# A change to a kernel

A Trainium2 kernel in raw Bass. Each change is traced through the code before it is run; then its result is given, and at the end why.

## The inputs

From the reference program:

~~~python
kernel_name = 'mk_audio_tower_d1_tok_audfeat1024_r4_37e0f7'
~~~

The reference program's inputs, by name, type and shape:

~~~text
x: float32 [32, 375, 256]
L0_tok_h0: float32 [8]
L0_attn_W_qkv: float32 [768, 256]
L0_ffn_w1: float32 [256, 1024]
L0_ffn_b1: float32 [1024]
L0_ffn_w2: float32 [1024, 256]
L0_ffn_b2: float32 [256]
~~~

## The kernel

This version passes the check below. Parts that the changes do not touch are left out, as marked.

~~~python
from contextlib import ExitStack
import numpy as np
import concourse.bass as bass
from concourse import mybir
F32 = mybir.dt.float32
F32R = mybir.dt.float32r
I32 = mybir.dt.int32
ALU = mybir.AluOpType
ACT = mybir.ActivationFunctionType
AX = mybir.AxisListType
P = 128
TAPS = 8
BLOCKS, BLOCK, LANE = 4, 25, 32
PACK = BLOCKS * BLOCK
GROUP = 4
COLS = GROUP * PACK
QUANT = 256.0
SEG = 64
ROUND_Q = 1.5 * 2.0 ** 23 / QUANT
ONE_PART = 15.9
class Group:
    def __init__(self, pairs, rest):
        self.rest = rest
        self.par = rest % 2
# ... lines 25 to 27 left out
    def __add__(self, d):
        return Group(self.pairs, self.rest + d)
def after(eng, sem, count):
    if not isinstance(count, int) or count > 0:
        eng.wait_ge(sem, count)
def audio_layer(nc, x, h0, w_qkv, w1, b1, w2, b2, out):
    B, N, D = x.shape
    NOUT = out.shape[1]
    FF = w1.shape[1]
    DC, FC = D // P, FF // P
    HALF = FC // 2
    NG = B // GROUP
    SCALE = float(D) ** -0.5
    EPS = 1e-5
# ... lines 42 to 45 left out
    MID = 2 * BLOCK + TAPS - 2
# ... lines 47 to 51 left out
    SECOND = band_at[2] + x_rows[3]
    BAND = SECOND + LANE
# ... lines 54 to 56 left out
    with ExitStack() as ctx:
        def sb(name, shape, dt=F32):
            return ctx.enter_context(nc.sbuf_tensor(name, shape, dt))
        def sem(name):
            return ctx.enter_context(nc.semaphore(name))
        ident = sb("ident", [P, P])
        taps = sb("taps", [MID, TAPS])
        offset = sb("offset", [MID, BAND])
        bands = sb("bands", [MID, BAND])
        lowpass = sb("lowpass", [P, 3, LANE])
        qk_h, qk_l = sb("qk_h", [P, DC, D], F32R), sb("qk_l", [P, DC, D], F32R)
        wv_h, wv_l = sb("wv_h", [P, DC, D], F32R), sb("wv_l", [P, DC, D], F32R)
# ... lines 69 to 75 left out
        eps = sb("eps", [P, GROUP])
        minus_half = sb("minus_half", [P, GROUP])
        next_seg = sb("next_seg", [P, 1])
        round_q = sb("round_q", [P, 1])
        column = sb("column", [P, 1])
        b1_row = sb("b1_row", [1, FF])
        bound = sb("bound", [1, 4])
        large = sb("large", [1, 1], I32)
        xs = sb("xs", [P, BLOCKS, GROUP, D])
        y = sb("y", [P, GROUP, D])
        stats = sb("stats", [P, GROUP, 6])
        moments = sb("moments", [P, GROUP, 2])
        vareps = sb("vareps", [P, GROUP])
        rstd = sb("rstd", [P, GROUP])
        xn = sb("xn", [P, 2, GROUP, D])
        x1_h, x1_l = sb("x1_h", [P, DC, COLS], F32R), sb("x1_l", [P, DC, COLS], F32R)
        x2_h, x2_l = sb("x2_h", [P, DC, COLS], F32R), sb("x2_l", [P, DC, COLS], F32R)
# ... lines 93 to 98 left out
        rinv = sb("rinv", [P, GROUP])
        probs_t = sb("probs_t", [NOUT, GROUP, P])
        h1 = sb("h1", [P, 2, GROUP, D])
# ... lines 102 to 107 left out
        def raw(tile, chunks, n):
            return tile[:, :, :, :].bitcast(F32).rearrange("p q c n -> p (q c n)")[:, 0:chunks * n].rearrange(
                "p (c n) -> p c n", c=chunks)
        w1_raw, w1_sq, w2_raw, wqkv_raw = raw(g1, DC, FF), raw(kq, DC, FF), raw(g0, FC, D), raw(seg, 3 * DC, D)
        placed = raw(kq, TAPS, BAND)[0:MID, :, :]
        psA = ctx.enter_context(nc.psum_tensor("psA", [P, GROUP, D], F32))
        psB = ctx.enter_context(nc.psum_tensor("psB", [P, 2, 512], F32))
        psC = ctx.enter_context(nc.psum_tensor("psC", [P, 2, 512], F32))
        psH = ctx.enter_context(nc.psum_tensor("psH", [P, 2, 512], F32))
        tokens_B = psB[:, :, :].rearrange("p a (b d) -> p (a b) d", d=D)
        def packed(ap):
            return ap.rearrange("p c (k l) -> p (c k) l", l=LANE)[:, :, 0:BLOCK]
        cleared = sem("cleared"); consts = sem("consts"); small_in = sem("small_in"); h0_in = sem("h0_in")
# ... lines 121 to 123 left out
        qk_split = sem("qk_split"); wv_split = sem("wv_split"); w1_split = sem("w1_split"); b_made = sem("b_made")
        w2_split = sem("w2_split"); w1_squared = sem("w1_squared"); norms_mm = sem("norms_mm")
        bound_done = sem("bound_done"); large_ready = sem("large_ready")
        b1_mm = sem("b1_mm"); b1_made = sem("b1_made")
        x_in = sem("x_in"); conv_done = sem("conv_done"); y_ready = sem("y_ready")
        bn_done = sem("bn_done"); moments_ready = sem("moments_ready"); vareps_done = sem("vareps_done")
        rstd_ready = sem("rstd_ready"); xn_ready = sem("xn_ready"); xt_done = sem("xt_done")
        xh_ready = sem("xh_ready"); xl_ready = sem("xl_ready")
        t_done = sem("t_done"); v_done = sem("v_done"); th_ready = sem("th_ready"); tl_ready = sem("tl_ready")
        v_ready = sem("v_ready"); s_done = sem("s_done"); top_done = sem("top_done"); mtop_ready = sem("mtop_ready")
        p_ready = sem("p_ready"); rinv_ready = sem("rinv_ready"); pt_done = sem("pt_done"); pt_ready = sem("pt_ready")
# ... lines 135 to 139 left out
        block = ctx.enter_context(nc.Block())
        def run(eng, iteration):
            def straight(i):
                iteration(Group(0, i), *(0 <= i + d < NG for d in (2, 1, 0, -1)))
            for i in (-2, -1, 0):
                straight(i)
            with eng.Fori(0, (NG - 3) // 2) as r:
                iteration(Group(r, 1), True, True, True, True)
                iteration(Group(r, 2), True, True, True, True)
            for i in range(1 + (NG - 3) // 2 * 2, NG + 1):
                straight(i)
# ... lines 151 to 172 left out
            def iteration(k, loads, stores):
                if loads:
                    load(k + 3)
                if stores:
                    store(k + -1)
# ... lines 178 to 187 left out
        def _(pool):
# ... lines 189 to 207 left out
            nc.gpsimd.memset(eps[:, :], EPS)
            nc.gpsimd.memset(minus_half[:, :], -0.5).then_inc(consts, 1)
            pool.wait_ge(consts, 2)
            for tile in (t_h, t_l, gl_h, gl_l):
                last = nc.gpsimd.memset(tile[:, :, :].bitcast(F32), 0.0)
            last.then_inc(cleared, 1)
            def inverse_std(n):
                after(pool, moments_ready, n + 1)
                after(pool, xn_ready, n)
                nc.gpsimd.tensor_tensor(vareps[:, :], moments[:, :, 1], eps[:, :], ALU.add).then_inc(vareps_done, 1)
                pool.wait_ge(vareps_done, n + 1)
                nc.gpsimd.tensor_tensor(rstd[:, :], vareps[:, :], minus_half[:, :], ALU.pow).then_inc(rstd_ready, 1)
            inverse_std(0)
            inverse_std(1)
            with pool.Fori(1, NG) as g:
                inverse_std(2 * g)
                inverse_std(2 * g + 1)
        @block.scalar
        def _(act):
            def copy(dst, src, scale=1.0):
                return nc.scalar.activation(dst, src, ACT.Copy, scale=scale)
            act.wait_ge(lowpass_mm, 1)
            for v, j in enumerate(band_of):
                last = copy(lowpass[0:x_rows[j], v, :], psC[0:x_rows[j], 0, v * LANE:(v + 1) * LANE])
            last.then_inc(lowpass_made, 1)
            def weights():
                act.wait_ge(qk_mm, 1)
                copy(qk_h[:, :, :], psB[:, :, 0:D]).then_inc(qk_split, 1)
                act.wait_ge(wv_mm, 1)
                copy(wv_h[:, :, :], psH[:, 0, :].rearrange("p (c d) -> p c d", c=DC)).then_inc(wv_split, 1)
                act.wait_ge(b1_mm, 1)
                copy(b1_q[:, :], psH[:, 1, 0:FC], QUANT).then_inc(b1_made, 1)
            def ff_weights():
                act.wait_ge(w1_in, 16)
                nc.scalar.activation(w1_sq, w1_raw, ACT.Square).then_inc(w1_squared, 1)
                copy(w1_h[:, :, :], w1_raw).then_inc(w1_split, 1)
                act.wait_ge(w2_in, 16)
                copy(w2_h[:, :, :], w2_raw).then_inc(w2_split, 1)
                act.wait_ge(w1_split, 2)
                act.wait_ge(w2_split, 2)
                act.wait_ge(norms_mm, 1)
                act.wait_ge(b1_made, 1)
                act.wait_ge(cleared, 3)
                act.wait_ge(large_ready, 1)
                return act.value_load(large[0:1, 0:1], min_val=0, max_val=1)
            def copy_y(n):
                act.wait_ge(conv_done, n.n + 1)
                after(act, h1_ready, n.n)
                copy(y[:, :, :], psA[:, :, :]).then_inc(y_ready, 1)
            def split_x(g, n, dst, src):
                act.wait_ge(xt_done, 2 * g.n + n + 1)
                if n == 0:
                    after(act, s_done, g.n)
                else:
                    after(act, h_done, FC * g.n)
                copy(dst[:, :, :].rearrange("p c (k l) -> p (c k) l", l=BLOCK), packed(src)).then_inc(xh_ready, 1)
            def split_t(f):
                act.wait_ge(t_done, f.n + 1)
                copy(t_h[:, :, :].rearrange("p c (k l) -> p c k l", l=LANE)[:, :, :, 0:BLOCK],
                     psC[:, :, 0:COLS].rearrange("p c (k l) -> p c k l", l=BLOCK)).then_inc(th_ready, 1)
            def copy_v(f):
                act.wait_ge(v_done, f.n + 1)
                after(act, pv_done, f.n)
                copy(vs[:, :, :], tokens_B[0:PACK, :, :]).then_inc(v_ready, 1)
            def softmax(f):
                act.wait_ge(mtop_ready, f.n + 1)
                after(act, pt_done, f.n)
                after(act, rinv_ready, f.n)
                for b in range(GROUP):
                    last = nc.scalar.activation(probs[:, b, 0:NOUT], psC[:, 0, b * P:b * P + NOUT], ACT.Exp,
                                                bias=minus_top[:, b:b + 1], scale=SCALE,
                                                accum_out=rowsum[:, b:b + 1])
                last.then_inc(p_ready, 1)
            def copy_p(f):
                act.wait_ge(pt_done, f.n + 1)
                after(act, pv_done, f.n)
                copy(probs_t[:, :, :], psC[0:NOUT, 1, :].rearrange("p (b n) -> p b n", b=GROUP)).then_inc(pt_ready, 1)
            def quantize(k, c):
                q = c // HALF
                act.wait_ge(h_done, FC * k.n + c + 1)
                if c % HALF == 0:
                    after(act, g_ready, 2 * k.n + q - 1)
                nc.scalar.activation(kq[:, q, c % HALF, :], psH[:, c % 2, 0:COLS], ACT.Identity,
                                     bias=b1_q[:, c:c + 1], scale=QUANT).then_inc(k_ready, 1)
            def gelu_starts(k, q):
                act.wait_ge(seg_ready, 2 * k.n + q + 1)
                nc.scalar.activation(g0[:, q, :, :], seg[:, q, :, :], ACT.Gelu, scale=1.0 / QUANT)
            def gelu_ends(k, q):
                nc.scalar.activation(g1[:, q, :, :], seg[:, q, :, :], ACT.Gelu, bias=next_seg[:, 0:1],
                                     scale=1.0 / QUANT).then_inc(gelu_done, 1)
            def unquantize(k, q, large_act):
                with act.If(large_act < 1):
                    act.wait_ge(m_ready, 2 * k.n + q + 1)
                    copy(gl_h[:, q * HALF:(q + 1) * HALF, :].rearrange("p c (k l) -> p (c k) l", l=LANE)[:, :, 0:BLOCK],
                         kq[:, q, :, :].rearrange("p c (k l) -> p (c k) l", l=BLOCK), 1.0 / QUANT).then_inc(g_ready, 1)
            def round_out(e, p):
                act.wait_ge(fo_done, GROUP * e.n + 2 * p + 2)
                if p == 0:
                    act.wait_ge(o_free[e.par], 16 * BLOCKS * e.half + 1)
                nc.scalar.activation(o[:, e.par, 2 * p:2 * p + 2, :], tokens_B[:, 2 * p:2 * p + 2, :],
                                     ACT.Identity, bias=round_q[:, 0:1]).then_inc(q_ready, 1)
            large_act = [None]
            def iteration(k, pre, attn, up, down):
                n, f, e = k + 2, k + 1, k + -1
                if up:
                    split_x(k, 1, x2_h, psC[:, :, :])
                if attn:
                    split_x(f, 0, x1_h, psB[:, :, :])
                if down:
                    gelu_starts(e, 1)
                if attn:
                    split_t(f)
                if up:
                    quantize(k, 0)
                if down:
                    gelu_ends(e, 1)
                if attn:
                    copy_v(f)
                if up:
                    quantize(k, 1)
                if down:
                    unquantize(e, 1, large_act[0])
                if up:
                    quantize(k, 2)
                if attn:
                    softmax(f)
                if up:
                    quantize(k, 3)
                if down:
                    round_out(e, 0)
                if attn:
                    copy_p(f)
                if up:
                    gelu_starts(k, 0)
                if down:
                    round_out(e, 1)
                if up:
                    gelu_ends(k, 0)
                    for c in range(HALF, FC):
                        quantize(k, c)
                    unquantize(k, 0, large_act[0])
                if pre:
                    copy_y(n)
                if isinstance(k.n, int) and k.n == -2:
                    weights()
                if isinstance(k.n, int) and k.n == -1:
                    large_act[0] = ff_weights()
            run(act, iteration)
        @block.vector
        def _(dve):
            nc.vector.memset(ones[:, :].bitcast(F32), 1.0)
            nc.vector.memset(column[:, :], 1.0)
            nc.vector.memset(next_seg[:, :], SEG / QUANT)
            nc.vector.memset(round_q[:, :], ROUND_Q).then_inc(b_made, 1)
            dve.wait_ge(h0_in, 16)
            dve.wait_ge(offsets_made, 1)
# ... lines 364 to 370 left out
            def split_lo(lo, src, hi):
                return nc.vector.tensor_tensor(lo, src, hi, ALU.subtract)
            def weights():
                dve.wait_ge(qk_split, 1)
                split_lo(qk_l[:, :, :], psB[:, :, 0:D], qk_h[:, :, :].bitcast(F32)).then_inc(qk_split, 1)
                dve.wait_ge(wv_split, 1)
                split_lo(wv_l[:, :, :], psH[:, 0, :].rearrange("p (c d) -> p c d", c=DC),
                         wv_h[:, :, :].bitcast(F32)).then_inc(wv_split, 1)
            def ff_weights():
                dve.wait_ge(small_in, 48)
                nc.vector.tensor_copy(b2_h[:, :], b2_s[:, :]).then_inc(b_made, 1)
                dve.wait_ge(b_made, 2)
                split_lo(b2_l[:, :], b2_s[:, :], b2_h[:, :].bitcast(F32)).then_inc(b_made, 1)
                dve.wait_ge(w1_split, 1)
                split_lo(w1_l[:, :, :], w1_raw, w1_h[:, :, :].bitcast(F32)).then_inc(w1_split, 1)
                dve.wait_ge(w2_split, 1)
                split_lo(w2_l[:, :, :], w2_raw, w2_h[:, :, :].bitcast(F32)).then_inc(w2_split, 1)
                dve.wait_ge(norms_mm, 1)
                nc.vector.tensor_reduce(bound[:, 0:1], psH[0:1, :, :], AX.XY, ALU.max)
                nc.vector.tensor_reduce(bound[:, 1:2], b1_row[:, :], AX.X, ALU.max,
                                        apply_absolute_value=True).then_inc(bound_done, 1)
                dve.wait_ge(bound_done, 1)
                nc.vector.tensor_scalar(bound[:, 2:3], bound[:, 1:2], -1.0, ONE_PART, ALU.mult,
                                        ALU.add).then_inc(bound_done, 1)
                dve.wait_ge(bound_done, 2)
                nc.vector.tensor_scalar(bound[:, 3:4], bound[:, 2:3], 0.0, bound[:, 2:3], ALU.max,
                                        ALU.mult).then_inc(bound_done, 1)
                dve.wait_ge(bound_done, 3)
                nc.vector.tensor_scalar(large[:, :], bound[:, 0:1], float(D), bound[:, 3:4], ALU.mult,
                                        ALU.is_ge).then_inc(large_ready, 1)
                dve.wait_ge(large_ready, 1)
                dve.wait_ge(cleared, 3)
                return dve.value_load(large[0:1, 0:1], min_val=0, max_val=1)
            def layer_norm(g, n, src):
                after(dve, moments_ready, 2 * g.n + n)
                for b in range(GROUP):
                    last = nc.vector.bn_stats(stats[:, b, :], src[:, b, :])
                last.then_inc(bn_done, 1)
                dve.wait_ge(bn_done, 2 * g.n + n + 1)
                after(dve, xn_ready, 2 * g.n + n)
                dve.nop(nofuse=True)
                for b in range(GROUP):
                    last = nc.vector.bn_aggr(moments[:, b, :], stats[:, b, :])
                last.then_inc(moments_ready, 1)
            def normalize(g, n, src):
                dve.wait_ge(rstd_ready, 2 * g.n + n + 1)
                after(dve, xt_done, 2 * g.n + n - 1)
                for b in range(GROUP):
                    last = nc.vector.tensor_scalar(xn[:, n, b, :], src[:, b, :], moments[:, b, 0:1],
                                                   rstd[:, b:b + 1], ALU.subtract, ALU.mult)
                last.then_inc(xn_ready, 1)
            def split_x(g, n, lo, src, hi):
                dve.wait_ge(xh_ready, 2 * g.n + n + 1)
                split_lo(lo[:, :, :].rearrange("p c (k l) -> p (c k) l", l=BLOCK), packed(src),
                         hi[:, :, :].bitcast(F32).rearrange("p c (k l) -> p (c k) l", l=BLOCK)).then_inc(xl_ready, 1)
            def split_t(f):
                dve.wait_ge(th_ready, f.n + 1)
                split_lo(t_l[:, :, :].rearrange("p c (k l) -> p c k l", l=LANE)[:, :, :, 0:BLOCK],
                         psC[:, :, 0:COLS].rearrange("p c (k l) -> p c k l", l=BLOCK),
                         t_h[:, :, :].bitcast(F32).rearrange("p c (k l) -> p c k l", l=LANE)[:, :, :, 0:BLOCK]
                         ).then_inc(tl_ready, 1)
            def row_tops(f):
                dve.wait_ge(s_done, f.n + 1)
                after(dve, mtop_ready, f.n)
                nc.vector.tensor_reduce(top[:, :], psC[:, 0, :].rearrange("p (b n) -> p b n", b=GROUP)[:, :, 0:NOUT],
                                        AX.X, ALU.max).then_inc(top_done, 1)
                dve.wait_ge(top_done, f.n + 1)
                after(dve, p_ready, f.n)
                nc.vector.tensor_scalar(minus_top[:, :], top[:, :], -SCALE, None, ALU.mult).then_inc(mtop_ready, 1)
            def inverse_sums(f):
                dve.wait_ge(p_ready, f.n + 1)
                after(dve, h1_ready, f.n)
                nc.vector.reciprocal(rinv[:, :], rowsum[:, :]).then_inc(rinv_ready, 1)
            def residual(f):
                dve.wait_ge(rinv_ready, f.n + 1)
                dve.wait_ge(pv_done, f.n + 1)
                after(dve, fin_ready, 2 * (f.n - 1))
                for b in range(GROUP):
                    last = nc.vector.scalar_tensor_tensor(out=h1[:, f.par, b, :], in0=psA[:, b, :],
                                                          scalar=rinv[:, b:b + 1], in1=y[:, b, :],
                                                          op0=ALU.mult, op1=ALU.add)
                last.then_inc(h1_ready, 1)
            def segments(k, q):
                dve.wait_ge(k_ready, FC * k.n + (q + 1) * HALF)
                nc.vector.tensor_scalar(seg[:, q, :, :], kq[:, q, :, :], -SEG, None,
                                        ALU.bitwise_and).then_inc(seg_ready, 1)
                dve.wait_ge(seg_ready, 2 * k.n + q + 1)
                nc.vector.tensor_scalar(kq[:, q, :, :], kq[:, q, :, :], SEG - 1, None,
                                        ALU.bitwise_and).then_inc(rest_done, 1)
            def slopes(k, q):
                dve.wait_ge(gelu_done, 2 * k.n + q + 1)
                nc.vector.tensor_tensor(g1[:, q, :, :], g1[:, q, :, :], g0[:, q, :, :],
                                        ALU.subtract).then_inc(slope_done, 1)
            def rises(k, q):
                dve.wait_ge(rest_done, 2 * k.n + q + 1)
                dve.wait_ge(slope_done, 2 * k.n + q + 1)
                nc.vector.scalar_tensor_tensor(out=g1[:, q, :, :], in0=kq[:, q, :, :], scalar=QUANT / SEG,
                                               in1=g1[:, q, :, :], op0=ALU.mult, op1=ALU.mult).then_inc(line_done, 1)
            def lines(k, q):
                dve.wait_ge(line_done, 2 * k.n + q + 1)
                nc.vector.scalar_tensor_tensor(out=kq[:, q, :, :], in0=g0[:, q, :, :], scalar=QUANT,
                                               in1=g1[:, q, :, :], op0=ALU.mult, op1=ALU.add).then_inc(m_ready, 1)
            def two_parts(k, q, large_dve):
                def half(gl):
                    return gl[:, q * HALF:(q + 1) * HALF, :].rearrange("p c (k l) -> p (c k) l", l=LANE)[:, :, 0:BLOCK]
                quanta = kq[:, q, :, :].rearrange("p c (k l) -> p (c k) l", l=BLOCK)
                with dve.If(large_dve > 0):
                    dve.wait_ge(m_ready, 2 * k.n + q + 1)
                    nc.vector.tensor_scalar(half(gl_h), quanta, 1.0 / QUANT, None, ALU.mult).then_inc(part_done, 1)
                    dve.wait_ge(part_done, 2 * k.n + q + 1)
                    nc.vector.scalar_tensor_tensor(out=half(gl_l), in0=quanta, scalar=1.0 / QUANT,
                                                   in1=half(gl_h).bitcast(F32), op0=ALU.mult,
                                                   op1=ALU.subtract).then_inc(g_ready, 1)
            def finish(e, p):
                dve.wait_ge(q_ready, 2 * e.n + p + 1)
                two = slice(2 * p, 2 * p + 2)
                nc.vector.scalar_tensor_tensor(out=o[:, e.par, two, :], in0=o[:, e.par, two, :], scalar=-ROUND_Q,
                                               in1=h1[:, e.par, two, :], op0=ALU.add,
                                               op1=ALU.add).then_inc(fin_ready, 1)
            large_dve = [None]
            def iteration(k, pre, attn, up, down):
                n, f, e = k + 2, k + 1, k + -1
                if up:
                    split_x(k, 1, x2_l, psC[:, :, :], x2_h)
                if attn:
                    split_x(f, 0, x1_l, psB[:, :, :], x1_h)
                if attn:
                    split_t(f)
                if down:
                    slopes(e, 1)
                    rises(e, 1)
                if attn:
                    row_tops(f)
                if down:
                    lines(e, 1)
                    two_parts(e, 1, large_dve[0])
                if up:
                    segments(k, 0)
                if attn:
                    inverse_sums(f)
                if down:
                    finish(e, 0)
                    finish(e, 1)
                if up:
                    slopes(k, 0)
                if attn:
                    residual(f)
                    dve.wait_ge(h1_ready, f.n + 1)
                    layer_norm(f, 1, h1[:, f.par, :, :])
                if up:
                    rises(k, 0)
                if attn:
                    normalize(f, 1, h1[:, f.par, :, :])
                if up:
                    lines(k, 0)
                    two_parts(k, 0, large_dve[0])
                    segments(k, 1)
                if pre:
                    dve.wait_ge(y_ready, n.n + 1)
                    layer_norm(n, 0, y)
                    normalize(n, 0, y)
                if isinstance(k.n, int) and k.n == -2:
                    weights()
                if isinstance(k.n, int) and k.n == -1:
                    large_dve[0] = ff_weights()
            run(dve, iteration)
        @block.tensor
        def _(pe):
# ... lines 539 to 544 left out
            pe.wait_ge(lowpass_made, 1)
            def weights():
                pe.wait_ge(qkv_in, 16)
                pe.wait_ge(consts, 1)
                for d in range(DC):
                    for c in range(DC):
                        last = nc.tensor.matmul(psB[:, d, 0:D], wqkv_raw[:, c, d * P:(d + 1) * P],
                                                wqkv_raw[:, DC + c, :], start=(c == 0), stop=(c == DC - 1))
                last.then_inc(qk_mm, 1)
                for d in range(DC):
                    for c in range(DC):
                        last = nc.tensor.transpose(psH[:, 0, d * D + c * P:d * D + (c + 1) * P],
                                                   wqkv_raw[:, 2 * DC + c, d * P:(d + 1) * P], ident[:, :])
                last.then_inc(wv_mm, 1)
                pe.wait_ge(small_in, 48)
                nc.tensor.transpose(psH[:, 1, 0:FC], b1_s[:, :], ident[0:FC, 0:FC]).then_inc(b1_mm, 1)
            def column_norms():
                pe.wait_ge(w1_squared, 1)
                pe.wait_ge(wv_split, 2)
                pe.wait_ge(b1_made, 1)
                for n in range(2):
                    for c in range(DC):
                        last = nc.tensor.matmul(psH[0:1, n, :], column[:, :], w1_sq[:, c, n * 512:(n + 1) * 512],
                                                start=(c == 0), stop=(c == DC - 1))
                last.then_inc(norms_mm, 1)
            def three_pass(dst, lhs, rhs):
                terms = [(c, a, b) for c in range(DC) for a, b in ((0, 0), (0, 1), (1, 0))]
                for n, (c, a, b) in enumerate(terms):
                    last = nc.tensor.matmul(dst, lhs(a, c), rhs(b, c), start=(n == 0), stop=(n == len(terms) - 1))
                return last
            x1, x2, t = (x1_h, x1_l), (x2_h, x2_l), (t_h, t_l)
            qk, wv, w1s = (qk_h, qk_l), (wv_h, wv_l), (w1_h, w1_l)
            def low_pass(n):
                pe.wait_ge(x_in, 16 * BLOCKS * (n.n + 1))
                after(pe, h1_ready, n.n)
                for b in range(0, GROUP, 2):
                    for j in range(BLOCKS):
                        K = x_rows[j]
                        last = nc.tensor.matmul(psA[LANE * j:LANE * (j + 1), b:b + 2, :],
                                                lowpass[0:K, variant[j], :], xs[0:K, j, b:b + 2, :],
                                                start=True, stop=True)
                last.then_inc(conv_done, 1)
            def transposes(g, n, dst):
                pe.wait_ge(xn_ready, 2 * g.n + n + 1)
                for b in range(GROUP):
                    for d in range(DC):
                        last = nc.tensor.transpose(dst[:, d, b * P:(b + 1) * P], xn[:, n, b, d * P:(d + 1) * P],
                                                   ident[:, :])
                last.then_inc(xt_done, 1)
            def queries_values(f):
                pe.wait_ge(xl_ready, 2 * f.n + 1)
                for d in range(DC):
                    last = three_pass(psC[:, d, 0:COLS], lambda a, c: qk[a][:, c, d * P:(d + 1) * P],
                                      lambda a, c: x1[a][:, c, :])
                last.then_inc(t_done, 1)
                for b in range(GROUP):
                    last = three_pass(tokens_B[0:PACK, b, :], lambda a, c: x1[a][:, c, b * PACK:(b + 1) * PACK],
                                      lambda a, c: wv[a][:, c, :])
                last.then_inc(v_done, 1)
            def scores(f):
                pe.wait_ge(tl_ready, f.n + 1)
                for b in range(GROUP):
                    last = three_pass(psC[:, 0, b * P:b * P + PACK], lambda a, c: t[a][:, c, b * P:(b + 1) * P],
                                      lambda a, c: x1[a][:, c, b * PACK:(b + 1) * PACK])
                last.then_inc(s_done, 1)
            def transpose_p(f):
                pe.wait_ge(p_ready, f.n + 1)
                for b in range(GROUP):
                    last = nc.tensor.transpose(psC[0:NOUT, 1, b * P:(b + 1) * P], probs[:, b, 0:NOUT], ident[:, :])
                last.then_inc(pt_done, 1)
            def attend(f):
                pe.wait_ge(pt_ready, f.n + 1)
                pe.wait_ge(v_ready, f.n + 1)
                pe.wait_ge(y_ready, f.n + 1)
                for b in range(GROUP):
                    last = nc.tensor.matmul(psA[:, b, :], probs_t[:, b, :], vs[0:NOUT, b, :], start=True, stop=True)
                last.then_inc(pv_done, 1)
            def up_chunk(k, c):
                if c == 0:
                    pe.wait_ge(xl_ready, 2 * k.n + 2)
                after(pe, k_ready, FC * k.n + c - 1)
                three_pass(psH[:, c % 2, 0:COLS], lambda a, d: w1s[a][:, d, c * P:(c + 1) * P],
                           lambda a, d: x2[a][:, d, :]).then_inc(h_done, 1)
            def down_seq(e, b, v_read, large_pe):
                if b == 0:
                    pe.wait_ge(g_ready, 2 * e.n + 2)
                    if v_read is not None:
                        pe.wait_ge(v_ready, v_read)
                    else:
                        after(pe, q_ready, 2 * e.n)
                dst = tokens_B[:, b, :]
                for c in range(FC):
                    for w in (w2_h, w2_l):
                        nc.tensor.matmul(dst, gl_h[:, c, b * P:(b + 1) * P], w[:, c, :],
                                         start=(c == 0 and w is w2_h), stop=False)
                with pe.If(large_pe > 0):
                    for c in range(FC):
                        nc.tensor.matmul(dst, gl_l[:, c, b * P:(b + 1) * P], w2_h[:, c, :], start=False, stop=False)
                nc.tensor.matmul(dst, ones[:, :], b2_h[:, :], start=False, stop=False)
                nc.tensor.matmul(dst, ones[:, :], b2_l[:, :], start=False, stop=True).then_inc(fo_done, 1)
            large_pe = [None]
            def iteration(k, pre, attn, up, down):
                n, f, e = k + 2, k + 1, k + -1
                v_read = f.n + 1 if attn else None
                if attn:
                    if isinstance(f.n, int) and f.n == 0:
                        pe.wait_ge(qk_split, 2)
                        pe.wait_ge(wv_split, 2)
                    after(pe, v_ready, f.n)
                    transposes(f, 0, psB)
                if up:
                    if isinstance(k.n, int) and k.n == 0:
                        pe.wait_ge(w1_split, 2)
                        pe.wait_ge(w2_split, 2)
                        pe.wait_ge(b_made, 3)
                        pe.wait_ge(large_ready, 1)
                        large_pe[0] = pe.value_load(large[0:1, 0:1], min_val=0, max_val=1)
                    up_chunk(k, 0)
                    up_chunk(k, 1)
                if attn:
                    if isinstance(f.n, int) and f.n == 0:
                        pe.wait_ge(cleared, 3)
                    queries_values(f)
                    scores(f)
                if up:
                    up_chunk(k, 2)
                    up_chunk(k, 3)
                if down:
                    down_seq(e, 0, v_read, large_pe[0])
                    down_seq(e, 1, v_read, large_pe[0])
                if attn:
                    transpose_p(f)
                if down:
                    down_seq(e, 2, v_read, large_pe[0])
                    down_seq(e, 3, v_read, large_pe[0])
                if attn:
                    attend(f)
                if up:
                    for c in range(HALF, FC):
                        up_chunk(k, c)
                if pre:
                    low_pass(n)
                if attn:
                    transposes(f, 1, psC)
                if isinstance(k.n, int) and k.n == -2:
                    weights()
                if isinstance(k.n, int) and k.n == -1:
                    column_norms()
            run(pe, iteration)
_INS = ["x", "L0_tok_h0", "L0_attn_W_qkv", "L0_ffn_w1", "L0_ffn_b1", "L0_ffn_w2", "L0_ffn_b2"]
_OUT = (32, 99, 256)
def kernel(**inputs):
# ... lines 697 to 702 left out
    for name in _INS:
        a = _np.ascontiguousarray(inputs[name])
        arrays[f"in_{name}"] = a
        args.append(nc.dram_tensor(f"in_{name}", a.shape, _mybir.dt.from_np(a.dtype), kind="ExternalInput").ap())
    args.append(nc.dram_tensor("out_0", _OUT, _mybir.dt.float32, kind="ExternalOutput").ap())
# ... lines 708 to 711 left out
~~~

## The check

Each version is built for the chip and then run in the instruction-level simulator with its race detector on. The run must end, and the outputs must be finite and agree with the reference within bounds. A version can fail by a data race, a semaphore race, a deadlock, NaN or inf, wrong values, a read of memory that it has not written, or a refusal by the build. The simulator fills memory that was never written with NaN and refuses most reads of bytes that still belong to an earlier tile.

## Change 1, to the kernel above

~~~diff
--- before.py
+++ after.py
@@ -61,8 +61,6 @@
             return ctx.enter_context(nc.semaphore(name))
         ident = sb("ident", [P, P])
         taps = sb("taps", [MID, TAPS])
-        offset = sb("offset", [MID, BAND])
-        bands = sb("bands", [MID, BAND])
         lowpass = sb("lowpass", [P, 3, LANE])
         qk_h, qk_l = sb("qk_h", [P, DC, D], F32R), sb("qk_l", [P, DC, D], F32R)
         wv_h, wv_l = sb("wv_h", [P, DC, D], F32R), sb("wv_l", [P, DC, D], F32R)
@@ -78,15 +76,14 @@
         next_seg = sb("next_seg", [P, 1])
         round_q = sb("round_q", [P, 1])
         column = sb("column", [P, 1])
-        b1_row = sb("b1_row", [1, FF])
         bound = sb("bound", [1, 4])
         large = sb("large", [1, 1], I32)
         xs = sb("xs", [P, BLOCKS, GROUP, D])
-        y = sb("y", [P, GROUP, D])
-        stats = sb("stats", [P, GROUP, 6])
-        moments = sb("moments", [P, GROUP, 2])
-        vareps = sb("vareps", [P, GROUP])
-        rstd = sb("rstd", [P, GROUP])
+        y = sb("y", [P, 2, GROUP, D])
+        stats = sb("stats", [P, 2, GROUP, 6])
+        moments = sb("moments", [P, 2, GROUP, 2])
+        vareps = sb("vareps", [P, 2, GROUP])
+        rstd = sb("rstd", [P, 2, GROUP])
         xn = sb("xn", [P, 2, GROUP, D])
         x1_h, x1_l = sb("x1_h", [P, DC, COLS], F32R), sb("x1_l", [P, DC, COLS], F32R)
         x2_h, x2_l = sb("x2_h", [P, DC, COLS], F32R), sb("x2_l", [P, DC, COLS], F32R)
@@ -110,6 +107,9 @@
                 "p (c n) -> p c n", c=chunks)
         w1_raw, w1_sq, w2_raw, wqkv_raw = raw(g1, DC, FF), raw(kq, DC, FF), raw(g0, FC, D), raw(seg, 3 * DC, D)
         placed = raw(kq, TAPS, BAND)[0:MID, :, :]
+        offset, bands = (y[0:MID, 1, :, :].rearrange("p b d -> p (b d)")[:, v * BAND:(v + 1) * BAND]
+                         for v in range(2))
+        b1_row = o[0:1, 0, :, :].rearrange("p b d -> p (b d)")
         psA = ctx.enter_context(nc.psum_tensor("psA", [P, GROUP, D], F32))
         psB = ctx.enter_context(nc.psum_tensor("psB", [P, 2, 512], F32))
         psC = ctx.enter_context(nc.psum_tensor("psC", [P, 2, 512], F32))
@@ -126,9 +126,9 @@
         bound_done = sem("bound_done"); large_ready = sem("large_ready")
         b1_mm = sem("b1_mm"); b1_made = sem("b1_made")
         x_in = sem("x_in"); conv_done = sem("conv_done"); y_ready = sem("y_ready")
-        bn_done = sem("bn_done"); moments_ready = sem("moments_ready"); vareps_done = sem("vareps_done")
-        rstd_ready = sem("rstd_ready"); xn_ready = sem("xn_ready"); xt_done = sem("xt_done")
-        xh_ready = sem("xh_ready"); xl_ready = sem("xl_ready")
+        bn_done, moments_ready, vareps_done, rstd_ready, xn_ready, xt_done, xh_ready, xl_ready = (
+            [sem(f"{what}_{n}") for n in (1, 2)] for what in (
+                "bn_done", "moments_ready", "vareps_done", "rstd_ready", "xn_ready", "xt_done", "xh_ready", "xl_ready"))
         t_done = sem("t_done"); v_done = sem("v_done"); th_ready = sem("th_ready"); tl_ready = sem("tl_ready")
         v_ready = sem("v_ready"); s_done = sem("s_done"); top_done = sem("top_done"); mtop_ready = sem("mtop_ready")
         p_ready = sem("p_ready"); rinv_ready = sem("rinv_ready"); pt_done = sem("pt_done"); pt_ready = sem("pt_ready")
@@ -211,17 +211,20 @@
             for tile in (t_h, t_l, gl_h, gl_l):
                 last = nc.gpsimd.memset(tile[:, :, :].bitcast(F32), 0.0)
             last.then_inc(cleared, 1)
-            def inverse_std(n):
-                after(pool, moments_ready, n + 1)
-                after(pool, xn_ready, n)
-                nc.gpsimd.tensor_tensor(vareps[:, :], moments[:, :, 1], eps[:, :], ALU.add).then_inc(vareps_done, 1)
-                pool.wait_ge(vareps_done, n + 1)
-                nc.gpsimd.tensor_tensor(rstd[:, :], vareps[:, :], minus_half[:, :], ALU.pow).then_inc(rstd_ready, 1)
-            inverse_std(0)
-            inverse_std(1)
-            with pool.Fori(1, NG) as g:
-                inverse_std(2 * g)
-                inverse_std(2 * g + 1)
+            def inverse_std(g, n):
+                pool.wait_ge(moments_ready[n], g.n + 1)
+                after(pool, xn_ready[n], g.n)
+                nc.gpsimd.tensor_tensor(vareps[:, n, :], moments[:, n, :, 1], eps[:, :],
+                                        ALU.add).then_inc(vareps_done[n], 1)
+                pool.wait_ge(vareps_done[n], g.n + 1)
+                nc.gpsimd.tensor_tensor(rstd[:, n, :], vareps[:, n, :], minus_half[:, :],
+                                        ALU.pow).then_inc(rstd_ready[n], 1)
+            def iteration(k, pre, attn, up, down):
+                if pre:
+                    inverse_std(k + 2, 0)
+                if attn:
+                    inverse_std(k + 1, 1)
+            run(pool, iteration)
         @block.scalar
         def _(act):
             def copy(dst, src, scale=1.0):
@@ -252,15 +255,15 @@
                 return act.value_load(large[0:1, 0:1], min_val=0, max_val=1)
             def copy_y(n):
                 act.wait_ge(conv_done, n.n + 1)
-                after(act, h1_ready, n.n)
-                copy(y[:, :, :], psA[:, :, :]).then_inc(y_ready, 1)
+                after(act, h1_ready, n.n - 1)
+                copy(y[:, n.par, :, :], psA[:, :, :]).then_inc(y_ready, 1)
             def split_x(g, n, dst, src):
-                act.wait_ge(xt_done, 2 * g.n + n + 1)
+                act.wait_ge(xt_done[n], g.n + 1)
                 if n == 0:
                     after(act, s_done, g.n)
                 else:
                     after(act, h_done, FC * g.n)
-                copy(dst[:, :, :].rearrange("p c (k l) -> p (c k) l", l=BLOCK), packed(src)).then_inc(xh_ready, 1)
+                copy(dst[:, :, :].rearrange("p c (k l) -> p (c k) l", l=BLOCK), packed(src)).then_inc(xh_ready[n], 1)
             def split_t(f):
                 act.wait_ge(t_done, f.n + 1)
                 copy(t_h[:, :, :].rearrange("p c (k l) -> p c k l", l=LANE)[:, :, :, 0:BLOCK],
@@ -309,29 +312,23 @@
             large_act = [None]
             def iteration(k, pre, attn, up, down):
                 n, f, e = k + 2, k + 1, k + -1
-                if up:
-                    split_x(k, 1, x2_h, psC[:, :, :])
-                if attn:
-                    split_x(f, 0, x1_h, psB[:, :, :])
                 if down:
                     gelu_starts(e, 1)
-                if attn:
+                    gelu_ends(e, 1)
+                if attn:
+                    copy_v(f)
                     split_t(f)
                 if up:
                     quantize(k, 0)
-                if down:
-                    gelu_ends(e, 1)
-                if attn:
-                    copy_v(f)
-                if up:
                     quantize(k, 1)
                 if down:
                     unquantize(e, 1, large_act[0])
+                if attn:
+                    softmax(f)
+                if pre:
+                    copy_y(n)
                 if up:
                     quantize(k, 2)
-                if attn:
-                    softmax(f)
-                if up:
                     quantize(k, 3)
                 if down:
                     round_out(e, 0)
@@ -345,11 +342,14 @@
                     gelu_ends(k, 0)
                     for c in range(HALF, FC):
                         quantize(k, c)
-                    unquantize(k, 0, large_act[0])
-                if pre:
-                    copy_y(n)
                 if isinstance(k.n, int) and k.n == -2:
                     weights()
+                if pre:
+                    split_x(n, 0, x1_h, psB[:, :, :])
+                if up:
+                    unquantize(k, 0, large_act[0])
+                if attn:
+                    split_x(f, 1, x2_h, psC[:, :, :])
                 if isinstance(k.n, int) and k.n == -1:
                     large_act[0] = ff_weights()
             run(act, iteration)
@@ -387,7 +387,7 @@
                 split_lo(w2_l[:, :, :], w2_raw, w2_h[:, :, :].bitcast(F32)).then_inc(w2_split, 1)
                 dve.wait_ge(norms_mm, 1)
                 nc.vector.tensor_reduce(bound[:, 0:1], psH[0:1, :, :], AX.XY, ALU.max)
-                nc.vector.tensor_reduce(bound[:, 1:2], b1_row[:, :], AX.X, ALU.max,
+                nc.vector.tensor_reduce(bound[:, 1:2], b1_row, AX.X, ALU.max,
                                         apply_absolute_value=True).then_inc(bound_done, 1)
                 dve.wait_ge(bound_done, 1)
                 nc.vector.tensor_scalar(bound[:, 2:3], bound[:, 1:2], -1.0, ONE_PART, ALU.mult,
@@ -402,27 +402,27 @@
                 dve.wait_ge(cleared, 3)
                 return dve.value_load(large[0:1, 0:1], min_val=0, max_val=1)
             def layer_norm(g, n, src):
-                after(dve, moments_ready, 2 * g.n + n)
-                for b in range(GROUP):
-                    last = nc.vector.bn_stats(stats[:, b, :], src[:, b, :])
-                last.then_inc(bn_done, 1)
-                dve.wait_ge(bn_done, 2 * g.n + n + 1)
-                after(dve, xn_ready, 2 * g.n + n)
+                after(dve, moments_ready[n], g.n)
+                for b in range(GROUP):
+                    last = nc.vector.bn_stats(stats[:, n, b, :], src[:, b, :])
+                last.then_inc(bn_done[n], 1)
+                dve.wait_ge(bn_done[n], g.n + 1)
+                after(dve, xn_ready[n], g.n)
                 dve.nop(nofuse=True)
                 for b in range(GROUP):
-                    last = nc.vector.bn_aggr(moments[:, b, :], stats[:, b, :])
-                last.then_inc(moments_ready, 1)
+                    last = nc.vector.bn_aggr(moments[:, n, b, :], stats[:, n, b, :])
+                last.then_inc(moments_ready[n], 1)
             def normalize(g, n, src):
-                dve.wait_ge(rstd_ready, 2 * g.n + n + 1)
-                after(dve, xt_done, 2 * g.n + n - 1)
-                for b in range(GROUP):
-                    last = nc.vector.tensor_scalar(xn[:, n, b, :], src[:, b, :], moments[:, b, 0:1],
-                                                   rstd[:, b:b + 1], ALU.subtract, ALU.mult)
-                last.then_inc(xn_ready, 1)
+                dve.wait_ge(rstd_ready[n], g.n + 1)
+                after(dve, xt_done[n], g.n)
+                for b in range(GROUP):
+                    last = nc.vector.tensor_scalar(xn[:, n, b, :], src[:, b, :], moments[:, n, b, 0:1],
+                                                   rstd[:, n, b:b + 1], ALU.subtract, ALU.mult)
+                last.then_inc(xn_ready[n], 1)
             def split_x(g, n, lo, src, hi):
-                dve.wait_ge(xh_ready, 2 * g.n + n + 1)
+                dve.wait_ge(xh_ready[n], g.n + 1)
                 split_lo(lo[:, :, :].rearrange("p c (k l) -> p (c k) l", l=BLOCK), packed(src),
-                         hi[:, :, :].bitcast(F32).rearrange("p c (k l) -> p (c k) l", l=BLOCK)).then_inc(xl_ready, 1)
+                         hi[:, :, :].bitcast(F32).rearrange("p c (k l) -> p (c k) l", l=BLOCK)).then_inc(xl_ready[n], 1)
             def split_t(f):
                 dve.wait_ge(th_ready, f.n + 1)
                 split_lo(t_l[:, :, :].rearrange("p c (k l) -> p c k l", l=LANE)[:, :, :, 0:BLOCK],
@@ -447,7 +447,7 @@
                 after(dve, fin_ready, 2 * (f.n - 1))
                 for b in range(GROUP):
                     last = nc.vector.scalar_tensor_tensor(out=h1[:, f.par, b, :], in0=psA[:, b, :],
-                                                          scalar=rinv[:, b:b + 1], in1=y[:, b, :],
+                                                          scalar=rinv[:, b:b + 1], in1=y[:, f.par, b, :],
                                                           op0=ALU.mult, op1=ALU.add)
                 last.then_inc(h1_ready, 1)
             def segments(k, q):
@@ -490,47 +490,49 @@
             large_dve = [None]
             def iteration(k, pre, attn, up, down):
                 n, f, e = k + 2, k + 1, k + -1
-                if up:
-                    split_x(k, 1, x2_l, psC[:, :, :], x2_h)
-                if attn:
-                    split_x(f, 0, x1_l, psB[:, :, :], x1_h)
+                if down:
+                    slopes(e, 1)
                 if attn:
                     split_t(f)
                 if down:
-                    slopes(e, 1)
                     rises(e, 1)
+                    lines(e, 1)
                 if attn:
                     row_tops(f)
                 if down:
-                    lines(e, 1)
                     two_parts(e, 1, large_dve[0])
+                if pre:
+                    dve.wait_ge(y_ready, n.n + 1)
+                    layer_norm(n, 0, y[:, n.par, :, :])
                 if up:
                     segments(k, 0)
+                if pre:
+                    normalize(n, 0, y[:, n.par, :, :])
                 if attn:
                     inverse_sums(f)
                 if down:
                     finish(e, 0)
                     finish(e, 1)
-                if up:
-                    slopes(k, 0)
                 if attn:
                     residual(f)
                     dve.wait_ge(h1_ready, f.n + 1)
                     layer_norm(f, 1, h1[:, f.par, :, :])
                 if up:
+                    slopes(k, 0)
+                if attn:
+                    normalize(f, 1, h1[:, f.par, :, :])
+                if up:
                     rises(k, 0)
-                if attn:
-                    normalize(f, 1, h1[:, f.par, :, :])
+                if isinstance(k.n, int) and k.n == -2:
+                    weights()
+                if pre:
+                    split_x(n, 0, x1_l, psB[:, :, :], x1_h)
                 if up:
                     lines(k, 0)
                     two_parts(k, 0, large_dve[0])
                     segments(k, 1)
-                if pre:
-                    dve.wait_ge(y_ready, n.n + 1)
-                    layer_norm(n, 0, y)
-                    normalize(n, 0, y)
-                if isinstance(k.n, int) and k.n == -2:
-                    weights()
+                if attn:
+                    split_x(f, 1, x2_l, psC[:, :, :], x2_h)
                 if isinstance(k.n, int) and k.n == -1:
                     large_dve[0] = ff_weights()
             run(dve, iteration)
@@ -576,7 +578,7 @@
             qk, wv, w1s = (qk_h, qk_l), (wv_h, wv_l), (w1_h, w1_l)
             def low_pass(n):
                 pe.wait_ge(x_in, 16 * BLOCKS * (n.n + 1))
-                after(pe, h1_ready, n.n)
+                after(pe, h1_ready, n.n - 1)
                 for b in range(0, GROUP, 2):
                     for j in range(BLOCKS):
                         K = x_rows[j]
@@ -585,22 +587,24 @@
                                                 start=True, stop=True)
                 last.then_inc(conv_done, 1)
             def transposes(g, n, dst):
-                pe.wait_ge(xn_ready, 2 * g.n + n + 1)
+                pe.wait_ge(xn_ready[n], g.n + 1)
                 for b in range(GROUP):
                     for d in range(DC):
                         last = nc.tensor.transpose(dst[:, d, b * P:(b + 1) * P], xn[:, n, b, d * P:(d + 1) * P],
                                                    ident[:, :])
-                last.then_inc(xt_done, 1)
-            def queries_values(f):
-                pe.wait_ge(xl_ready, 2 * f.n + 1)
+                last.then_inc(xt_done[n], 1)
+            def values(f):
+                pe.wait_ge(xl_ready[0], f.n + 1)
+                for b in range(GROUP):
+                    last = three_pass(tokens_B[0:PACK, b, :], lambda a, c: x1[a][:, c, b * PACK:(b + 1) * PACK],
+                                      lambda a, c: wv[a][:, c, :])
+                last.then_inc(v_done, 1)
+            def queries(f):
+                after(pe, xl_ready[1], f.n)
                 for d in range(DC):
                     last = three_pass(psC[:, d, 0:COLS], lambda a, c: qk[a][:, c, d * P:(d + 1) * P],
                                       lambda a, c: x1[a][:, c, :])
                 last.then_inc(t_done, 1)
-                for b in range(GROUP):
-                    last = three_pass(tokens_B[0:PACK, b, :], lambda a, c: x1[a][:, c, b * PACK:(b + 1) * PACK],
-                                      lambda a, c: wv[a][:, c, :])
-                last.then_inc(v_done, 1)
             def scores(f):
                 pe.wait_ge(tl_ready, f.n + 1)
                 for b in range(GROUP):
@@ -612,16 +616,16 @@
                 for b in range(GROUP):
                     last = nc.tensor.transpose(psC[0:NOUT, 1, b * P:(b + 1) * P], probs[:, b, 0:NOUT], ident[:, :])
                 last.then_inc(pt_done, 1)
-            def attend(f):
+            def attend(f, y_read):
                 pe.wait_ge(pt_ready, f.n + 1)
                 pe.wait_ge(v_ready, f.n + 1)
-                pe.wait_ge(y_ready, f.n + 1)
+                pe.wait_ge(y_ready, y_read)
                 for b in range(GROUP):
                     last = nc.tensor.matmul(psA[:, b, :], probs_t[:, b, :], vs[0:NOUT, b, :], start=True, stop=True)
                 last.then_inc(pv_done, 1)
             def up_chunk(k, c):
                 if c == 0:
-                    pe.wait_ge(xl_ready, 2 * k.n + 2)
+                    pe.wait_ge(xl_ready[1], k.n + 1)
                 after(pe, k_ready, FC * k.n + c - 1)
                 three_pass(psH[:, c % 2, 0:COLS], lambda a, d: w1s[a][:, d, c * P:(c + 1) * P],
                            lambda a, d: x2[a][:, d, :]).then_inc(h_done, 1)
@@ -646,14 +650,16 @@
             def iteration(k, pre, attn, up, down):
                 n, f, e = k + 2, k + 1, k + -1
                 v_read = f.n + 1 if attn else None
-                if attn:
-                    if isinstance(f.n, int) and f.n == 0:
+                first = k.n if isinstance(k.n, int) else None
+                if attn:
+                    if first == -1:
                         pe.wait_ge(qk_split, 2)
                         pe.wait_ge(wv_split, 2)
-                    after(pe, v_ready, f.n)
-                    transposes(f, 0, psB)
-                if up:
-                    if isinstance(k.n, int) and k.n == 0:
+                        pe.wait_ge(cleared, 3)
+                    values(f)
+                    queries(f)
+                if up:
+                    if first == 0:
                         pe.wait_ge(w1_split, 2)
                         pe.wait_ge(w2_split, 2)
                         pe.wait_ge(b_made, 3)
@@ -662,10 +668,9 @@
                     up_chunk(k, 0)
                     up_chunk(k, 1)
                 if attn:
-                    if isinstance(f.n, int) and f.n == 0:
-                        pe.wait_ge(cleared, 3)
-                    queries_values(f)
                     scores(f)
+                if pre:
+                    low_pass(n)
                 if up:
                     up_chunk(k, 2)
                     up_chunk(k, 3)
@@ -678,17 +683,20 @@
                     down_seq(e, 2, v_read, large_pe[0])
                     down_seq(e, 3, v_read, large_pe[0])
                 if attn:
-                    attend(f)
+                    attend(f, n.n + 1 if pre else f.n + 1)
                 if up:
                     for c in range(HALF, FC):
                         up_chunk(k, c)
+                if first == -2:
+                    weights()
+                    pe.wait_ge(qk_split, 2)
                 if pre:
-                    low_pass(n)
+                    after(pe, v_ready, f.n + 1 if attn else 0)
+                    after(pe, q_ready, 2 * (e.n + 1) if down else 0)
+                    transposes(n, 0, psB)
                 if attn:
                     transposes(f, 1, psC)
-                if isinstance(k.n, int) and k.n == -2:
-                    weights()
-                if isinstance(k.n, int) and k.n == -1:
+                if first == -1:
                     column_norms()
             run(pe, iteration)
 _INS = ["x", "L0_tok_h0", "L0_attn_W_qkv", "L0_ffn_w1", "L0_ffn_b1", "L0_ffn_w2", "L0_ffn_b2"]
~~~

### Trace

1. The diff in order:
   - `offset`, `bands` and `b1_row` lose their tensors.
   - `y`, `stats`, `moments`, `vareps` and `rstd` get a second half.
   - `offset` and `bands` become views of `y[0:MID, 1]`; `b1_row` becomes a view of `o[0:1, 0]`.
   - Eight semaphores become pairs, index 0 for the first norm and 1 for the second.
   - Pool: `inverse_std(g, n)` now goes through `run`.
   - Act: `copy_y` writes `y[n.par]` after `h1_ready` n-1; `split_x` moves to the iteration's end, for group n (norm 0) and f (norm 1).
   - DVE: norm code is indexed by n, `residual` reads `y[f.par]`, order changes.
   - PE: `low_pass` waits h1_ready n-1 and runs after `scores`; `values` and `queries` separate; `attend` takes `y_read`; `transposes(n, 0, psB)` moves to the end behind v_ready and q_ready.

2. Space and shapes. D=256, DC=2, FF=1024, FC=8, HALF=4, NG=8. `y` grows by 4096 bytes and the small tiles by 96+32+16+16=160. `b1_row` gives back 4096, and `offset` and `bands` give back 8*BAND. BAND is likely at least 2*LANE=64; 20 columns already cover the 160. Do the views fit? `placed` holds TAPS*BAND elements in kq's 3200, so BAND is at most 400 and 2*BAND at most 800 of 1024. `b1_row` needs 1024 and `o[0:1, 0]` has 4*256=1024. The eight extra semaphores leave the named total below the 256 on the core, of which some are reserved.

3. Who overwrites the aliased bytes? `y[:, 1]` is first written by `copy_y(1)` at k=-1. Act has passed `lowpass_mm` by then, so the lowpass matmuls that read `bands` are complete. Most of the setup chain (lines 364 to 370 and 539 to 544) is left out. `b1_row` is loaded under small_in, and DVE reads it after `dve.wait_ge(small_in, 48)`. `o[0]` is first written by `round_out(0, 0)` at k=1, and Act waited `large_ready` in `ff_weights`, which follows that read. The initial +1 in the `o_free` wait comes from a line left out; the printed lines show no writer of `o` before that.

4. Trip counts: straight k=-2,-1,0; loop k=1..4; straight k=5..8. pre holds for k up to 5, attn for -1..6, up for 0..7, down for 1..8. Pool does (k+2,0) then (k+1,1); DVE does `layer_norm(n, 0)` then `layer_norm(f, 1)`. The orders agree. At k=-2 `n.n - 1` is -1 and at k=-1 it is 0; `after` skips both.

5. Norm semaphores. For group g: bn_stats waits moments_ready[n]>=g, which frees stats. bn_aggr waits bn_done[n]>=g+1 and xn_ready[n]>=g, which frees moments from normalize(g-1); that followed rstd_ready, so Pool's read is over too. Pool waits xn_ready[n]>=g before vareps and rstd, and vareps_done[n]>=g+1 between its two operations. xn[n] is rewritten after xt_done[n]>=g. Each semaphore has one incrementing engine.

6. k=-2. PE: low_pass(0), weights, `pe.wait_ge(qk_split, 2)`, transposes(0,0). Act: copy_y(0), weights, split_x(0,0). DVE: norm(0,0), weights, split_x(0,0). Could the transposes overwrite psB while qk is being split? qk_split reaches 2 only after Act's copy and then DVE's subtraction. No cycle appears.

7. psB in a middle trip, k=1 (f=2, n=3, e=0). values(2) waits xl_ready[0]>=3, so both splits of transposes(2,0) are done. down_seq(0) waits v_ready>=3. transposes(3,0) waits v_ready>=3 and q_ready>=2, so copy_v(2) and both round_out(0) reads are over. At k=7 and 8 attn is false; down_seq waits q_ready>=12 and 14, the counts of the previous groups.

8. psC. queries(2) waits xl_ready[1]>=2, closing split_x(1,1). For queries(0) there is no wait, but PE passed `lowpass_made`, after Act's read. scores waits tl_ready. transpose_p waits p_ready; attend waits pt_ready. After those, transposes(f,1) finds both banks free.

9. psA. low_pass(3) waits h1_ready>=2, residual(1) done. attend(2) waits y_ready>=4, so copy_y(3) has read psA. `y[1]` is rewritten by copy_y(3) after h1_ready>=2, meaning residual(1) has read it. residual(2) reads `y[0]`.

10. k=6 lacks low_pass(8), so what keeps attend(7) off residual(6)'s read of psA? Its y_ready>=8 was met earlier. It also waits pt_ready>=8, which follows softmax(7), which waits mtop_ready>=8. DVE increments that in row_tops(7), after it had itself waited `h1_ready` >= 7 following residual(6). The Trainium skill's PSUM rule asks for semaphore guards by bank; this chain supplies one. transposes(6,1) with xn_ready[1]>=7 gives a second.

11. x1 and x2. split_x(3,0) waits s_done>=3: scores(2), and values and queries ahead of it, are finished. split_x(2,1) waits h_done>=16: all chunks of group 1 are done. The low halves follow xh_ready. The zeroed tiles: PE waits `cleared` 3 before values(0), so split_t(0), which needs t_done, follows the memsets.

12. Feed-forward buffers. gelu_starts(0,1) now leads k=1; it waits seg_ready>=2, from the end of DVE's k=0. g0[:,0] rewritten in group k: quantize(k,0) waited g_ready>=2k-1, after lines(k-1,0). quantize(k,4) waits g_ready>=2k, given by unquantize(e,1) or two_parts(e,1), both earlier. unquantize(k,0) writes gl_h after round_out(e,1), whose fo_done>=4e+4 closes the down_seq reads; DVE's large path follows finish(e,1). segments(k,1) follows slopes(e,1), which saw gelu_done>=2e+2.

13. Deadlock at k=1. PE chunks 0 and 1 need k_ready up to 8, from the previous trip. Act copy_v, split_t feed DVE split_t, then scores, row_tops, softmax. low_pass(3) needs h1_ready>=2, from the previous trip. copy_y(3) then frees DVE's y_ready wait; Act goes on to quantize 2 and 3, so segments(1,0) gets k_ready>=12. round_out(0,0) needs down_seq 0 and 1, fed by g_ready>=2. copy_p frees attend, then chunks 4 to 7. DVE passes inverse_sums, finish, residual, normalize(2,1). PE transposes(3,0) frees Act split_x(3,0), then DVE's, then lines(1,0), then Act unquantize(1,0). Act's split_x precedes its unquantize and DVE's split_x precedes lines: consistent.

14. k=-1. PE: values, queries, scores, low_pass(1), transpose_p, attend(0) with y_ready>=2, transposes(1,0), transposes(0,1), column_norms. Act: copy_v, split_t, softmax, copy_y(1), copy_p, both splits, ff_weights. DVE matches. xs for group 1 comes from the load at k=-2 (load and its waits are left out). column_norms waits w1_squared, which Act gives after transposes(0,1); no cycle.

15. Same-engine reads after writes on DVE: rises waits slope_done, lines waits line_done, residual waits rinv_ready, layer_norm(f,1) follows `dve.wait_ge(h1_ready, f.n + 1)`, normalize follows rstd_ready. These waits are needed per the Trainium skill's VectorE page on same-engine read-after-write, and all are present.

16. Weighing: no fault was found in printed lines. The riskiest new access is transposes(n,0) into psB before the iteration ends, closed by `after(pe, q_ready, 2 * (e.n + 1) if down else 0)` with its v_ready companion. Residual risk lies in the left-out setup that touches the aliased y and o. The forecast is a pass.

Verdict before the run: it passes the check (chance of passing: 86 in 100).

### Result

The version passed the check.

## Why change 1 passed

A near version deadlocked:

~~~text
DeadlockException: Deadlock detected!
simulate(): machine quiescent with 24 timeline(s) still parked — deadlock:
  core 0 I-1543: parked on SemWait { wait: SyncWait { sync_type: semaphore, id: 114, ant_name: Some("qk_split"), wait_mode: sem_ge_imm, wait_value: Some(2), wait_reg: None }, receive_overhead_ns: 12 }
  core 0 I-241: parked on SemWait { wait: SyncWait { sync_type: semaphore, id: 130, ant_name: Some("moments_ready_1"), wait_mode: sem_ge_imm, wait_value: Some(2), wait_reg: None }, receive_overhead_ns: 8 }
[cut]
~~~

From that version to this one:

~~~diff
--- before.py
+++ after.py
@@ -343,4 +343,6 @@
                     for c in range(HALF, FC):
                         quantize(k, c)
+                if isinstance(k.n, int) and k.n == -2:
+                    weights()
                 if pre:
                     split_x(n, 0, x1_h, psB[:, :, :])
@@ -349,6 +351,4 @@
                 if attn:
                     split_x(f, 1, x2_h, psC[:, :, :])
-                if isinstance(k.n, int) and k.n == -2:
-                    weights()
                 if isinstance(k.n, int) and k.n == -1:
                     large_act[0] = ff_weights()
@@ -524,4 +524,6 @@
                 if up:
                     rises(k, 0)
+                if isinstance(k.n, int) and k.n == -2:
+                    weights()
                 if pre:
                     split_x(n, 0, x1_l, psB[:, :, :], x1_h)
@@ -532,6 +534,4 @@
                 if attn:
                     split_x(f, 1, x2_l, psC[:, :, :], x2_h)
-                if isinstance(k.n, int) and k.n == -2:
-                    weights()
                 if isinstance(k.n, int) and k.n == -1:
                     large_dve[0] = ff_weights()
~~~

The easiest place to break was k=-2. The tensor engine runs `weights()`, then `pe.wait_ge(qk_split, 2)`, then `transposes(n, 0, psB)`. That wait keeps the transposes off psB while it still holds the weight product.

`qk_split` reaches 2 only after both scalar and vector `weights()` have incremented it. In this version both calls stand before `split_x(n, 0, ...)`, so the wait can be met.

In the near version they followed `split_x`. The scalar `split_x` waits for `xt_done[0]` >= 1, which only the transposes give. The vector `split_x` waits for `xh_ready[0]` >= 1, which the scalar one gives. The transposes wait for `qk_split`, which closes the cycle.

I-1543, parked on `qk_split` with `wait_value: Some(2)`, fits that tensor wait. I-241, on `moments_ready_1` >= 2, is likely Pool's `inverse_std` for group 1, a consequence of the vector engine stopping in k=-2. The cut message does not name the engines. Moving the two calls is the whole difference between the versions.

The rule comes from the code: an engine must issue its increments before it blocks on work that waits for them. The simulator pass itself proves nothing about a chip.

The trace in hindsight. Step 6 decided the case: it lists `weights` before `split_x(0,0)` on both engines and traces `qk_split` to 2 through the scalar copy and the vector subtraction. It does not spell out the return edge through `xt_done[0]`, and its "No cycle appears" is brief. Step 16 instead ranks the steady-state psB access as riskiest; that access is also guarded, by the `v_ready` and `q_ready` waits.

Step 2's lower limit of 64 for BAND is a guess, though BAND >= 20 is enough for its sum. Step 3 (the setup readers of the aliased views, the b1 load, the `o_free` start) and step 14 (the x load) rest on left-out lines. The result settles those doubts for the simulator check only.

To carry over. When work is moved earlier across engines behind a new semaphore wait, walk the first trip on each engine and check that the one-time setup which feeds that wait is issued before anything that needs the moved work.
